# Dilated attention with FP8 gating, then causal attention with mixture of experts

A Trainium2 kernel in Tile, and a series of changes to it. Each change is traced through the code, then its result is given.

The kernel keeps all 8192 token rows in SBUF as `xs` and first loops over 16 segments of 512 tokens, in which TensorE forms scores and products in three PSUM pools while ScalarE, VectorE and GpSimd do the exponentials, normalisations and gating. A routing block then computes two gates and two slots per token, and the generator `dispatch()` scatters normalised tokens into the DRAM tile `disp` while `Attention(es, 0)` runs. A loop over 32 blocks of 512 slots reads `disp`, applies the expert weights and writes `eout`. The outputs of the first batch are then finished, and the other three batches run attention and gather their expert rows from `eout`. The framework derives semaphore waits from the reads and writes of each tile, and it frees a slot only after all accessors of its tile.

## The inputs

The reference program's inputs, by name, type and shape:

~~~text
L0_attn_x: float32 [4, 2048, 256]
L0_attn_Wqkv: float32 [768, 256]
L0_attn_Wout: float32 [256, 256]
L0_ffn_weight_fp8: float32 [256, 256]
L0_ffn_bias: float32 [256]
L0_ffn_input_scale: float32 [1]
L0_ffn_weight_scale: float32 [1]
L1_attn_wq: float32 [256, 256]
L1_attn_bq: float32 [256]
L1_attn_wk: float32 [256, 256]
L1_attn_bk: float32 [256]
L1_attn_wv: float32 [256, 256]
L1_attn_bv: float32 [256]
L1_attn_wo: float32 [256, 256]
L1_attn_bo: float32 [256]
L1_ffn_wg: float32 [256, 8]
L1_ffn_w1: float32 [8, 256, 1024]
L1_ffn_b1: float32 [8, 1024]
L1_ffn_w2: float32 [8, 1024, 256]
L1_ffn_b2: float32 [8, 256]
~~~

## The kernel

This version passes the check below.

~~~python
from contextlib import ExitStack
import numpy as np
import concourse.bass as bass
import concourse.tile as tile
from concourse import mybir
from concourse._compat import with_exitstack
from concourse.masks import make_identity
F32 = mybir.dt.float32
I32 = mybir.dt.int32
AF = mybir.ActivationFunctionType
ALU = mybir.AluOpType
AX = mybir.AxisListType
PSUM = bass.MemoryType.PSUM
DRAM = bass.MemoryType.DRAM
P = 128
B, M, D = 4, 2048, 256
H, HD = 16, 16
NT = B * M // P
TPB = M // P
SEG, DIL = 512, 8
NSEG = B * M // SEG
SPT = SEG // P
KN = SEG // DIL
BLK = 64
E, HID = 8, 1024
CAP = 2 * (B * M // E)
NSLOT = E * CAP
LN_EPS = 1e-5
FP8_MAX = 448.0
SCALE = HD ** -0.5
NEG = -1e30
def bc(ap, shape):
    return ap.to_broadcast(list(shape))
@with_exitstack
def d2_kernel(ctx: ExitStack, tc: tile.TileContext, t: dict):
    nc = tc.nc
    x_d = t["x"].rearrange("b m d -> (b m) d")
    out_d = t["out"].rearrange("b m d -> (b m) d")
    const = ctx.enter_context(tc.tile_pool(name="const", bufs=1))
    dram = ctx.enter_context(tc.tile_pool(name="dram", bufs=1, space=DRAM))
    ps_sc = ctx.enter_context(tc.tile_pool(name="ps_sc", bufs=2, space=PSUM))
    ps_av = ctx.enter_context(tc.tile_pool(name="ps_av", bufs=2, space=PSUM))
    ps_mm = ctx.enter_context(tc.tile_pool(name="ps_mm", bufs=2, space=PSUM))
    def sc_tile():
        return ps_sc.tile([P, 2, 512], F32, tag="sc", name="sc")
    def av_tile():
        return ps_av.tile([P, 512], F32, tag="av", name="av")
    def mm_tile():
        return ps_mm.tile([P, 512], F32, tag="mm", name="mm")
    disp = dram.tile([NSLOT + P, D], F32, tag="disp", name="disp")
    eout = dram.tile([NSLOT, D], F32, tag="eout", name="eout")
    s_hold = dram.tile([M, D], F32, tag="s_hold", name="s_hold")
    xs = []
    for g in range(NSEG):
        xt = const.tile([P, SPT, D], F32, tag=f"x{g}", name=f"x{g}")
        xs.append(xt)
    def load_x(g):
        nc.sync.dma_start(
            out=xs[g], in_=x_d[g * SEG : (g + 1) * SEG, :].rearrange("(a p) d -> p a d", p=P)
        )
    load_x(0)
    def x_tile(T):
        return xs[T // SPT][:, T % SPT, :]
    ident = const.tile([P, P], F32, tag="ident", name="ident")
    make_identity(nc, ident)
    nhalf = const.tile([P, NT], F32, tag="nhalf", name="nhalf")
    nc.gpsimd.memset(nhalf, -0.5)
    mask_q = const.tile([P, 1, P], F32, tag="mask_q", name="mask_q")
    nc.gpsimd.memset(mask_q, 0.0)
    nc.gpsimd.affine_select(
        out=mask_q[:, 0, :], in_=mask_q[:, 0, :], compare_op=ALU.is_ge, fill=NEG,
        base=0, pattern=[[-1, P]], channel_multiplier=1,
    )
    mask_k = const.tile([P, 1, P], F32, tag="mask_k", name="mask_k")
    nc.gpsimd.memset(mask_k, 0.0)
    nc.gpsimd.affine_select(
        out=mask_k[:, 0, :], in_=mask_k[:, 0, :], compare_op=ALU.is_ge, fill=NEG,
        base=0, pattern=[[1, P]], channel_multiplier=-1,
    )
    mean1 = const.tile([P, NT], F32, tag="mean1", name="mean1")
    rstd1 = const.tile([P, NT], F32, tag="rstd1", name="rstd1")
    gates = const.tile([P, 2, NT], F32, tag="gates", name="gates")
    slot_g = const.tile([P, 2, NT], I32, tag="slot_g", name="slot_g")
    slot_s = const.tile([P, 2, NT], I32, tag="slot_s", name="slot_s")
    early = ExitStack()
    logits = early.enter_context(tc.tile_pool(name="early", bufs=1)).tile(
        [P, NT, E], F32, tag="logits", name="logits"
    )
    def load_wT(pool, ap, tag, n=D):
        w = pool.tile([P, 2, n], F32, tag=tag, name=tag)
        nc.scalar.dma_start(out=w, in_=ap.rearrange("(c p) n -> p c n", p=P))
        return w
    def load_row(pool, ap, tag, n):
        w = pool.tile([P, n], F32, tag=tag, name=tag)
        nc.scalar.dma_start(out=w, in_=ap.partition_broadcast(P))
        return w
    def ln_stats(small, g, mean, rstd):
        st = small.tile([P, SPT, 6], F32, tag="bn", name="bn")
        mv = small.tile([P, SPT, 2], F32, tag="mv", name="mv")
        for a in range(SPT):
            nc.vector.bn_stats(st[:, a, :], xs[g][:, a, :])
            nc.vector.bn_aggr(mv[:, a, :], st[:, a, :])
        nc.vector.tensor_copy(mean, mv[:, :, 0])
        ve = small.tile([P, SPT], F32, tag="ve", name="ve")
        nc.vector.tensor_scalar(ve, mv[:, :, 1], LN_EPS, None, ALU.add)
        nc.gpsimd.tensor_tensor(rstd, ve, nhalf[:, :SPT], ALU.pow)
    def normalize(out, T, mean, rstd):
        nc.vector.tensor_scalar(out, x_tile(T), mean, rstd, ALU.subtract, ALU.mult)
    def transpose2(out, in_):
        tp = mm_tile()
        for c in range(2):
            nc.tensor.transpose(tp[:, c * P : (c + 1) * P], in_[:, c * P : (c + 1) * P], ident)
        nc.scalar.copy(out, tp[:, : 2 * P].rearrange("p (c t) -> p c t", c=2))
    def silu(pool, z):
        e = pool.tile([P, D], F32, tag="se", name="se")
        nc.vector.tensor_scalar(e, z, -87.0, None, ALU.max)
        nc.scalar.activation(e, e, AF.Exp, scale=-1.0)
        nc.vector.tensor_scalar(e, e, 1.0, None, ALU.add)
        nc.vector.reciprocal(e, e)
        nc.gpsimd.tensor_tensor(z, z, e, ALU.mult)
    with ExitStack() as l0:
        w0 = l0.enter_context(tc.tile_pool(name="w0", bufs=1))
        p2 = l0.enter_context(tc.tile_pool(name="l0p2", bufs=2))
        p6 = l0.enter_context(tc.tile_pool(name="l0p6", bufs=6))
        small = l0.enter_context(tc.tile_pool(name="l0small", bufs=4))
        wqkv = load_wT(w0, t["WqkvT"], "wqkv", 3 * D)
        load_x(1)
        wout = load_wT(w0, t["WoutT"], "wout")
        w8 = load_wT(w0, t["w8T"], "w8")
        bias = load_row(w0, t["bias"], "bias", D)
        wg = load_wT(w0, t["wg"], "wg", E)
        isc = load_row(w0, t["in_scale"], "isc", 1)
        wsc = load_row(w0, t["w_scale"], "wsc", 1)
        inv_isc = w0.tile([P, 1], F32, tag="inv_isc", name="inv_isc")
        nc.vector.reciprocal(inv_isc, isc)
        nc.vector.tensor_scalar(w8, w8, wsc, isc, ALU.mult, ALU.mult)
        zero = w0.tile([P, NSLOT * D // (NSEG * P)], F32, tag="zero", name="zero")
        nc.gpsimd.memset(zero, 0.0)
        zr = NSLOT // NSEG
        hmask = w0.tile([P, 2], F32, tag="hmask", name="hmask")
        nc.sync.dma_start(out=hmask, in_=t["hmask"])
        dmask = w0.tile([P, 2], F32, tag="dmask", name="dmask")
        nc.sync.dma_start(out=dmask, in_=t["dmask"])
        vbds = []
        for i in range(2):
            v_ = w0.tile([P, 8, 2, HD + 1], F32, tag=f"vbd{i}", name=f"vbd{i}")
            nc.vector.tensor_copy(v_[:, :, :, HD], bc(dmask[:, None, :], [P, 8, 2]))
            vbds.append(v_)
        for g in range(NSEG):
            if g + 2 < NSEG:
                load_x(g + 2)
            nc.sync.dma_start(
                out=disp[g * zr : (g + 1) * zr, :].rearrange("(p a) d -> p (a d)", p=P), in_=zero
            )
            mean = small.tile([P, SPT], F32, tag="mean", name="mean")
            rstd = small.tile([P, SPT], F32, tag="rstd", name="rstd")
            ln_stats(small, g, mean, rstd)
            xn = p2.tile([P, SPT, D], F32, tag="xn", name="xn")
            for a in range(SPT):
                normalize(xn[:, a, :], g * SPT + a, mean[:, a : a + 1], rstd[:, a : a + 1])
            xnT = p2.tile([P, 2, SEG], F32, tag="xnT", name="xnT")
            for c in range(2):
                tp = mm_tile()
                for a in range(SPT):
                    nc.tensor.transpose(
                        tp[:, a * P : (a + 1) * P], xn[:, a, c * P : (c + 1) * P], ident
                    )
                nc.scalar.copy(xnT[:, c, :], tp)
            xdil = p2.tile([P, 2, 2, KN], F32, tag="xdil", name="xdil")
            for u in range(2):
                nc.gpsimd.tensor_copy(xdil[:, :, u, :], xnT[:, :, ::DIL])
            xq = p2.tile([P, 2, SEG], F32, tag="xq", name="xq")
            nc.vector.tensor_scalar(xq, xnT, inv_isc, FP8_MAX, ALU.mult, ALU.min)
            nc.vector.tensor_scalar(xq, xq, -FP8_MAX, None, ALU.max)
            mag = p2.tile([P, 2, SEG], F32, tag="mag", name="mag")
            nc.vector.tensor_scalar(
                mag.bitcast(I32), xq.bitcast(I32), 0x7F800000, None, ALU.bitwise_and
            )
            nc.vector.tensor_scalar(mag, mag, 2.0 ** -6, 1.5 * 2.0 ** 20, ALU.max, ALU.mult)
            nc.gpsimd.tensor_tensor(xq, xq, mag, ALU.add)
            nc.gpsimd.tensor_tensor(xq, xq, mag, ALU.subtract)
            qT = p2.tile([P, 2, SEG], F32, tag="qT", name="qT")
            for ec in range(2):
                pq = mm_tile()
                for c in range(2):
                    nc.tensor.matmul(
                        pq, lhsT=wqkv[:, c, ec * P : (ec + 1) * P], rhs=xnT[:, c, :],
                        start=(c == 0), stop=(c == 1),
                    )
                nc.scalar.mul(qT[:, ec, :], pq, SCALE)
            pk = mm_tile()
            for ec in range(2):
                for c in range(2):
                    nc.tensor.matmul(
                        pk[:, ec * KN : (ec + 1) * KN],
                        lhsT=wqkv[:, c, D + ec * P : D + (ec + 1) * P], rhs=xdil[:, c, 0, :],
                        start=(c == 0), stop=(c == 1),
                    )
            kbd = p2.tile([P, 2, 2, KN], F32, tag="kbd", name="kbd")
            for ec in range(2):
                nc.vector.tensor_tensor(
                    kbd[:, ec, :, :],
                    bc(pk[:, None, ec * KN : (ec + 1) * KN], [P, 2, KN]),
                    bc(hmask[:, :, None], [P, 2, KN]), ALU.mult,
                )
            pv = mm_tile()
            for c in range(2):
                nc.tensor.matmul(
                    pv[:, :D], lhsT=xdil[:, c, :, :].rearrange("p u k -> p (u k)"),
                    rhs=wqkv[:, c, 2 * D : 3 * D], start=(c == 0), stop=(c == 1),
                )
            vbd = vbds[g % 2]
            for u in range(2):
                nc.vector.tensor_scalar(
                    vbd[:, :, u, 0:HD],
                    pv[:, :D].rearrange("p (j u d) -> p j u d", u=2, d=HD)[:, :, u, :],
                    dmask[:, u : u + 1], None, ALU.mult,
                )
            ws = []
            for ec in range(2):
                for jp in range(2):
                    sc = sc_tile()
                    for u in range(2):
                        r0 = 32 * (2 * jp + u)
                        nc.tensor.matmul(
                            sc[:, u, :],
                            lhsT=kbd[r0 : r0 + 32, ec, :, :].rearrange("p u k -> p (u k)"),
                            rhs=qT[r0 : r0 + 32, ec, :], start=True, stop=True,
                        )
                    scv = sc.rearrange("p u (n m) -> p (u n) m", m=BLK)
                    cm = small.tile([P, 2 * SEG // BLK], F32, tag="cm", name="cm")
                    nc.vector.tensor_reduce(cm, scv, AX.X, ALU.max)
                    w = p6.tile([P, 2, SEG], F32, tag="w", name="w")
                    nc.vector.tensor_tensor(
                        w.rearrange("p u (n m) -> p (u n) m", m=BLK), scv,
                        bc(cm[:, :, None], [P, 2 * SEG // BLK, BLK]), ALU.subtract,
                    )
                    nc.scalar.activation(w, w, AF.Exp)
                    ws.append(w)
            for a in range(SPT):
                cols = slice(a * P, (a + 1) * P)
                av = av_tile()
                for j in range(8):
                    nc.tensor.matmul(
                        av[:, j * 34 : (j + 1) * 34], lhsT=ws[j // 2][:, j % 2, cols],
                        rhs=vbd[:, j, :, :].rearrange("p u d -> p (u d)"), start=True, stop=True,
                    )
                avv = av[:, : 8 * 34].rearrange("p (h d) -> p h d", d=HD + 1)
                den = small.tile([P, H], F32, tag="den", name="den")
                nc.vector.tensor_scalar(den, avv[:, :, HD], 1e-10, None, ALU.add)
                nc.vector.reciprocal(den, den)
                y = p2.tile([P, D], F32, tag="y", name="y")
                nc.vector.tensor_tensor(
                    y.rearrange("p (h d) -> p h d", d=HD), avv[:, :, 0:HD],
                    bc(den[:, :, None], [P, H, HD]), ALU.mult,
                )
                yT = p2.tile([P, 2, P], F32, tag="yT", name="yT")
                transpose2(yT, y)
                po = mm_tile()
                for c in range(2):
                    nc.tensor.matmul(
                        po[:, :D], lhsT=yT[:, c, :], rhs=wout[:, c, :],
                        start=(c == 0), stop=(c == 1),
                    )
                for c in range(2):
                    nc.tensor.matmul(
                        po[:, D:], lhsT=xq[:, c, cols], rhs=w8[:, c, :],
                        start=(c == 0), stop=(c == 1),
                    )
                z = p2.tile([P, D], F32, tag="z", name="z")
                nc.vector.tensor_tensor(z, po[:, D:], bias, ALU.add)
                s = p2.tile([P, D], F32, tag="s", name="s")
                nc.scalar.copy(s, po[:, :D])
                silu(p2, z)
                nc.gpsimd.tensor_tensor(s, s, z, ALU.mult)
                xt = x_tile(g * SPT + a)
                nc.gpsimd.tensor_tensor(xt, xt, s, ALU.add)
            ts_ = slice(g * SPT, (g + 1) * SPT)
            ln_stats(small, g, mean1[:, ts_], rstd1[:, ts_])
            xTs = []
            for a in range(SPT):
                T = g * SPT + a
                x1n = p2.tile([P, D], F32, tag="x1n", name="x1n")
                normalize(x1n, T, mean1[:, T : T + 1], rstd1[:, T : T + 1])
                x1nT = p2.tile([P, 2, P], F32, tag="x1nT", name="x1nT", bufs=4)
                transpose2(x1nT, x1n)
                xTs.append(x1nT)
            pl = mm_tile()
            for a in range(SPT):
                for c in range(2):
                    nc.tensor.matmul(
                        pl[:, a * E : (a + 1) * E], lhsT=xTs[a][:, c, :], rhs=wg[:, c, :],
                        start=(c == 0), stop=(c == 1),
                    )
            nc.scalar.copy(logits[:, ts_, :], pl[:, : SPT * E].rearrange("p (a e) -> p a e", e=E))
    with ExitStack() as rt:
        rp = rt.enter_context(tc.tile_pool(name="route", bufs=1))
        FULL = [P, NT, E]
        KJ = 2 * NT
        def rtile(shape, tag):
            return rp.tile(shape, F32, tag=tag, name=tag)
        erev = rtile([P, 1, E], "erev")
        nc.gpsimd.iota(
            erev[:, 0, :], pattern=[[-1, E]], base=E, channel_multiplier=0,
            allow_small_or_imprecise_dtypes=True,
        )
        ecap = rtile([P, 1, E], "ecap")
        nc.gpsimd.iota(
            ecap[:, 0, :], pattern=[[CAP, E]], base=0, channel_multiplier=0,
            allow_small_or_imprecise_dtypes=True,
        )
        trash = rtile([P, 1], "trash")
        nc.gpsimd.iota(
            trash, pattern=[[0, 1]], base=NSLOT, channel_multiplier=1,
            allow_small_or_imprecise_dtypes=True,
        )
        ones = rtile([P, P], "ones")
        nc.gpsimd.memset(ones, 1.0)
        tri = rtile([P, P], "tri")
        nc.gpsimd.affine_select(
            out=tri, in_=ones, compare_op=ALU.is_gt, fill=0.0,
            base=0, pattern=[[1, P]], channel_multiplier=-1,
        )
        sm = rtile(FULL, "sm")
        red = rtile([P, NT], "red")
        nc.vector.tensor_reduce(red, logits, AX.X, ALU.max)
        nc.vector.tensor_tensor(sm, logits, bc(red[:, :, None], FULL), ALU.subtract)
        nc.scalar.activation(sm, sm, AF.Exp)
        nc.vector.tensor_reduce(red, sm, AX.X, ALU.add)
        nc.vector.reciprocal(red, red)
        nc.vector.tensor_tensor(sm, sm, bc(red[:, :, None], FULL), ALU.mult)
        oh = rp.tile([P, 2, NT, E], F32, tag="oh", name="oh")
        key = rtile(FULL, "key")
        kmax = rtile([P, NT], "kmax")
        for k in range(2):
            top = gates[:, k, :]
            nc.vector.tensor_reduce(top, sm, AX.X, ALU.max)
            nc.vector.tensor_tensor(key, sm, bc(top[:, :, None], FULL), ALU.is_equal)
            nc.vector.tensor_tensor(key, key, bc(erev, FULL), ALU.mult)
            nc.vector.tensor_reduce(kmax, key, AX.X, ALU.max)
            nc.vector.tensor_tensor(oh[:, k], key, bc(kmax[:, :, None], FULL), ALU.is_equal)
            if k == 0:
                nc.vector.scalar_tensor_tensor(
                    sm.rearrange("p t e -> p (t e)"), oh[:, 0].rearrange("p t e -> p (t e)"),
                    -2.0, sm.rearrange("p t e -> p (t e)"), ALU.mult, ALU.add,
                )
        nc.vector.tensor_tensor(red, gates[:, 0, :], gates[:, 1, :], ALU.add)
        nc.vector.reciprocal(red, red)
        nc.vector.tensor_tensor(gates, gates, bc(red[:, None, :], [P, 2, NT]), ALU.mult)
        pad = NT * E
        scan = [rtile([P, pad + KJ * E], f"scan{i}") for i in range(2)]
        for s_ in scan:
            nc.vector.memset(s_[:, :pad], 0.0)
        ohf = oh.rearrange("p k t e -> p (k t e)")
        for half in range(2):
            cols = slice(half * 512, (half + 1) * 512)
            pt = mm_tile()
            nc.tensor.matmul(pt, lhsT=ones, rhs=ohf[:, cols], start=True, stop=True)
            nc.scalar.copy(scan[0][:, pad + half * 512 : pad + (half + 1) * 512], pt)
        cur, step = 0, 1
        while step < KJ:
            a_, b_ = scan[cur], scan[1 - cur]
            nc.vector.tensor_tensor(
                b_[:, pad:], a_[:, pad:], a_[:, pad - step * E : pad - step * E + KJ * E], ALU.add
            )
            cur, step = 1 - cur, step * 2
        before = scan[cur][:, pad - E : pad - E + KJ * E]
        place = rtile([P, KJ, E], "place")
        placef = place.rearrange("p j e -> p (j e)")
        for half in range(2):
            cols = slice(half * 512, (half + 1) * 512)
            pw = mm_tile()
            nc.tensor.matmul(pw, lhsT=tri, rhs=ohf[:, cols], start=True, stop=True)
            nc.vector.tensor_tensor(placef[:, cols], pw, before[:, cols], ALU.add)
        nc.vector.tensor_tensor(placef, placef, ohf, ALU.mult)
        loc = rtile([P, KJ], "loc")
        nc.vector.tensor_reduce(loc, place, AX.X, ALU.add)
        nc.vector.tensor_tensor(
            place, oh.rearrange("p k t e -> p (k t) e"), bc(ecap, [P, KJ, E]), ALU.mult
        )
        base = rtile([P, KJ], "base")
        nc.vector.tensor_reduce(base, place, AX.X, ALU.add)
        valid = rtile([P, KJ], "valid")
        nc.vector.tensor_scalar(valid, loc, float(CAP), None, ALU.is_lt)
        nc.vector.tensor_scalar(loc, loc, float(CAP - 1), None, ALU.min)
        nc.vector.tensor_tensor(base, base, loc, ALU.add)
        nc.vector.tensor_copy(slot_g.rearrange("p k t -> p (k t)"), base)
        gf = gates.rearrange("p k t -> p (k t)")
        nc.vector.tensor_tensor(gf, gf, valid, ALU.mult)
        nc.vector.tensor_scalar(base, base, trash, None, ALU.subtract)
        nc.vector.tensor_tensor(base, base, valid, ALU.mult)
        nc.vector.tensor_scalar(base, base, trash, None, ALU.add)
        nc.vector.tensor_copy(slot_s.rearrange("p k t -> p (k t)"), base)
    early.close()
    w1p = ctx.enter_context(tc.tile_pool(name="w1p", bufs=1))
    wqk = load_wT(w1p, t["wqkT"], "wqk", 2 * D)
    wv = load_wT(w1p, t["wvT"], "wv")
    wo = load_wT(w1p, t["woT"], "wo")
    bqk = load_row(w1p, t["bqk"], "bqk", 2 * D)
    bv = load_row(w1p, t["bv"], "bv", D)
    bo = load_row(w1p, t["bo"], "bo", D)
    rope = w1p.tile([P, TPB, 2, HD // 2], F32, tag="rope", name="rope")
    nc.sync.dma_start(out=rope, in_=t["rope"].rearrange("(i p) s f -> p i s f", p=P))
    fp = ctx.enter_context(tc.tile_pool(name="final", bufs=2))
    def dispatch():
        for T in range(NT):
            x1n = fp.tile([P, D], F32, tag="o0", name="x1s", bufs=3)
            normalize(x1n, T, mean1[:, T : T + 1], rstd1[:, T : T + 1])
            for k in range(2):
                nc.gpsimd.indirect_dma_start(
                    out=disp[:, :],
                    out_offset=bass.IndirectOffsetOnAxis(ap=slot_s[:, k, T : T + 1], axis=0),
                    in_=x1n[:, :], in_offset=None,
                )
            yield
    def gather(T):
        os_ = []
        for k in range(2):
            o = fp.tile([P, D], F32, tag=f"o{k}", name=f"o{k}", bufs=3)
            nc.gpsimd.indirect_dma_start(
                out=o[:, :], out_offset=None, in_=eout[:, :],
                in_offset=bass.IndirectOffsetOnAxis(ap=slot_g[:, k, T : T + 1], axis=0),
            )
            os_.append(o)
        return os_
    def finish(T, s, os_):
        z = fp.tile([P, D], F32, tag="fz", name="fz")
        nc.vector.tensor_scalar(z, os_[0], gates[:, 0, T : T + 1], None, ALU.mult)
        nc.vector.scalar_tensor_tensor(z, os_[1], gates[:, 1, T : T + 1], z, ALU.mult, ALU.add)
        silu(fp, z)
        nc.gpsimd.tensor_tensor(z, z, s, ALU.mult)
        nc.gpsimd.tensor_tensor(z, z, x_tile(T), ALU.add)
        nc.sync.dma_start(out=out_d[T * P : (T + 1) * P, :], in_=z)
    class Attention:
        def __init__(self, es, b):
            self.b = b
            self.es = es
            self.keep = es.enter_context(tc.tile_pool(name=f"ak{b}", bufs=1))
            self.p2 = es.enter_context(tc.tile_pool(name=f"ap{b}", bufs=2))
            self.kT = self.keep.tile([P, 4, M], F32, tag="kT", name="kT")
            self.va = []
            for i in range(TPB):
                v_ = self.keep.tile([P, H * (HD + 1) + 15], F32, tag=f"va{i}", name=f"va{i}")
                nc.vector.memset(v_, 1.0)
                self.va.append(v_)
            self.qTb = {}
        def prep(self, qb):
            p2, kT = self.p2, self.kT
            qTb = p2.tile([P, 4, SEG], F32, tag="qTb", name="qTb")
            self.qTb[qb] = qTb
            for r in range(4):
                i = 4 * qb + r
                T = self.b * TPB + i
                x1n = p2.tile([P, D], F32, tag="x1n", name="x1n")
                normalize(x1n, T, mean1[:, T : T + 1], rstd1[:, T : T + 1])
                x1nT = p2.tile([P, 2, P], F32, tag="x1nT", name="x1nT")
                transpose2(x1nT, x1n)
                pqk = mm_tile()
                for c in range(2):
                    nc.tensor.matmul(
                        pqk, lhsT=x1nT[:, c, :], rhs=wqk[:, c, :], start=(c == 0), stop=(c == 1)
                    )
                qk = p2.tile([P, 2 * H, HD // 2, 2], F32, tag="qk", name="qk")
                nc.vector.tensor_tensor(qk.rearrange("p h f s -> p (h f s)"), pqk, bqk, ALU.add)
                pv = mm_tile()
                for c in range(2):
                    nc.tensor.matmul(
                        pv[:, :D], lhsT=x1nT[:, c, :], rhs=wv[:, c, :],
                        start=(c == 0), stop=(c == 1),
                    )
                nc.vector.tensor_tensor(
                    self.va[i][:, : H * (HD + 1)].rearrange("p (h d) -> p h d", d=HD + 1)[:, :, 0:HD],
                    pv[:, :D].rearrange("p (h d) -> p h d", d=HD),
                    bv.rearrange("p (h d) -> p h d", d=HD), ALU.add,
                )
                yield
                shp = [P, 2 * H, HD // 2]
                sin = bc(rope[:, i, 0:1, :], shp)
                cos = bc(rope[:, i, 1:2, :], shp)
                qa = p2.tile([P, H, 32], F32, tag="qa", name="qa")
                ka = p2.tile([P, H, 32], F32, tag="ka", name="ka")
                nc.gpsimd.memset(qa, 0.0)
                nc.gpsimd.memset(ka, 1.0)
                hf = HD // 2
                for lo, f0, f1, op in ((0, cos, sin, ALU.subtract), (hf, sin, cos, ALU.add)):
                    ra = p2.tile(shp, F32, tag="ra", name="ra")
                    rb = p2.tile(shp, F32, tag="rb", name="rb", bufs=1)
                    nc.vector.tensor_tensor(ra, qk[:, :, :, 0], f0, ALU.mult)
                    nc.vector.tensor_tensor(rb, qk[:, :, :, 1], f1, ALU.mult)
                    nc.vector.tensor_tensor(qa[:, :, lo : lo + hf], ra[:, :H], rb[:, :H], op)
                    nc.vector.tensor_tensor(ka[:, :, lo : lo + hf], ra[:, H:], rb[:, H:], op)
                qT = p2.tile([P, 4, P], F32, tag="qT", name="qT")
                self.transpose4(qT, qa)
                self.transpose4(kT[:, :, i * P : (i + 1) * P], ka)
                yield
                mp = p2.tile([P, H, 4], F32, tag="mp", name="mp")
                for pr in range(H // 2):
                    g, j0 = pr // 2, 2 * (pr % 2)
                    for kc in range(qb + 1):
                        w = SEG if kc < qb else (r + 1) * P
                        sc = sc_tile()
                        for u in range(2):
                            r0 = 32 * (j0 + u)
                            nc.tensor.matmul(
                                sc[:, u, :w], lhsT=qT[r0 : r0 + HD, g, :],
                                rhs=kT[r0 : r0 + HD, g, kc * SEG : kc * SEG + w],
                                start=True, stop=True,
                            )
                        if kc == qb:
                            dg = sc[:, :, r * P : w]
                            nc.vector.tensor_tensor(dg, dg, bc(mask_q, [P, 2, P]), ALU.add)
                        nc.vector.tensor_reduce(
                            mp[:, 2 * pr : 2 * pr + 2, kc], sc[:, :, :w], AX.X, ALU.max
                        )
                        yield
                nc.vector.tensor_reduce(qa[:, :, HD], mp[:, :, : qb + 1], AX.X, ALU.max, negate=True)
                self.transpose4(qTb[:, :, r * P : (r + 1) * P], qa)
                yield
        def transpose4(self, out, in_):
            tp = mm_tile()
            for g in range(4):
                nc.tensor.transpose(
                    tp[:, g * P : (g + 1) * P],
                    in_[:, 4 * g : 4 * g + 4, :].rearrange("p h d -> p (h d)"), ident,
                )
            nc.scalar.copy(out, tp.rearrange("p (g t) -> p g t", g=4))
        def attend(self, qb):
            p2, kT, qTb = self.p2, self.kT, self.qTb.pop(qb)
            T0 = self.b * TPB + 4 * qb
            y = p2.tile([P, 4, D], F32, tag="y", name="y", bufs=1)
            n = 4 * qb + 4
            for g in range(4):
                av = av_tile()
                def weigh(kt, pt, c0):
                    for j in range(4):
                        h = 4 * g + j
                        nc.tensor.matmul(
                            av[32 * j : 32 * j + 32, c0:],
                            lhsT=self.va[kt][:, h * (HD + 1) : h * (HD + 1) + 32],
                            rhs=pt[:, j, c0:], start=(kt == 0), stop=(kt == n - 1),
                        )
                late = None
                for kt in range(n):
                    c0 = max(0, kt - 4 * qb) * P
                    pt = p2.tile([P, 4, SEG], F32, tag="pt", name="pt")
                    for pr in range(2):
                        sc = sc_tile()
                        for u in range(2):
                            r0 = 32 * (2 * pr + u)
                            nc.tensor.matmul(
                                sc[:, u, c0:], lhsT=kT[r0 : r0 + HD + 1, g, kt * P : (kt + 1) * P],
                                rhs=qTb[r0 : r0 + HD + 1, g, c0:], start=True, stop=True,
                            )
                        if kt >= 4 * qb:
                            dg = sc[:, :, c0 : c0 + P]
                            nc.vector.tensor_tensor(dg, dg, bc(mask_k, [P, 2, P]), ALU.add)
                        nc.scalar.activation(
                            pt[:, 2 * pr : 2 * pr + 2, c0:], sc[:, :, c0:], AF.Exp, scale=SCALE
                        )
                    if late is not None:
                        weigh(*late)
                    late = (kt, pt, c0)
                    yield
                weigh(*late)
                avs = p2.tile([P, SEG], F32, tag="avs", name="avs", bufs=1)
                nc.scalar.copy(avs, av)
                tp = mm_tile()
                for r in range(4):
                    nc.tensor.transpose(
                        tp[:, r * P : (r + 1) * P], avs[:, r * P : (r + 1) * P], ident
                    )
                tpv = tp.rearrange("p (r h d) -> p r h d", r=4, h=4)
                den = p2.tile([P, 4, 4], F32, tag="den", name="den")
                nc.vector.reciprocal(den, tpv[:, :, :, HD])
                nc.vector.tensor_tensor(
                    y[:, :, g * 4 * HD : (g + 1) * 4 * HD].rearrange("p r (h d) -> p r h d", d=HD),
                    tpv[:, :, :, 0:HD], bc(den[:, :, :, None], [P, 4, 4, HD]), ALU.mult,
                )
                yield
            for r in range(4):
                T = T0 + r
                os_ = gather(T) if self.b else None
                yT = p2.tile([P, 2, P], F32, tag="yT", name="yT")
                transpose2(yT, y[:, r, :])
                po = mm_tile()
                for c in range(2):
                    nc.tensor.matmul(
                        po[:, :D], lhsT=yT[:, c, :], rhs=wo[:, c, :], start=(c == 0), stop=(c == 1)
                    )
                s = fp.tile([P, D], F32, tag="s", name="s")
                nc.vector.tensor_tensor(s, po[:, :D], bo, ALU.add)
                if self.b:
                    finish(T, s, os_)
                else:
                    nc.sync.dma_start(out=s_hold[T * P : (T + 1) * P, :], in_=s)
                yield
        def run(self, side=iter(())):
            for _ in self.prep(0):
                pass
            for qb in range(4):
                one = self.attend(qb)
                if qb == 3:
                    for k, _ in enumerate(one):
                        if k % 2:
                            next(side, None)
                    continue
                two = self.prep(qb + 1)
                n1 = 4 * (4 * qb + 4 + 1) + 4
                n2 = 4 * (3 + 8 * (qb + 2))
                done = 0
                for k in range(n1):
                    next(one, None)
                    if k % 2:
                        next(side, None)
                    while done * n1 < (k + 1) * n2:
                        next(two, None)
                        done += 1
                for gen in (one, two):
                    for _ in gen:
                        pass
            for _ in side:
                pass
    with ExitStack() as es:
        Attention(es, 0).run(dispatch())
    with ExitStack() as mo:
        wp = mo.enter_context(tc.tile_pool(name="mow", bufs=2))
        mp_ = mo.enter_context(tc.tile_pool(name="mop", bufs=2))
        def load_expert(e):
            w1 = wp.tile([P, 2, HID], F32, tag="w1", name="w1")
            nc.scalar.dma_start(out=w1, in_=t["w1"][e].rearrange("(c p) n -> p c n", p=P))
            w2 = wp.tile([P, 8, D], F32, tag="w2", name="w2")
            nc.scalar.dma_start(out=w2, in_=t["w2"][e].rearrange("(c p) n -> p c n", p=P))
            b1 = wp.tile([P, 8], F32, tag="b1", name="b1")
            nc.scalar.dma_start(out=b1, in_=t["b1"][e])
            b2 = wp.tile([P, D], F32, tag="b2", name="b2")
            nc.scalar.dma_start(out=b2, in_=t["b2"][e].partition_broadcast(P))
            return w1, w2, b1, b2
        def load_slots(n):
            xd = mp_.tile([P, 4, D], F32, tag="xd", name="xd", bufs=3)
            nc.sync.dma_start(
                out=xd, in_=disp[n * 512 : (n + 1) * 512, :].rearrange("(a p) d -> p a d", p=P)
            )
            return xd
        NB = NSLOT // 512
        wnext = load_expert(0)
        ahead = [load_slots(0), load_slots(1)]
        for n in range(NB):
            if n % (NB // E) == 0:
                w1, w2, b1, b2 = wnext
                if n // (NB // E) + 1 < E:
                    wnext = load_expert(n // (NB // E) + 1)
            xd = ahead.pop(0)
            if n + 2 < NB:
                ahead.append(load_slots(n + 2))
            xT = mp_.tile([P, 2, 512], F32, tag="xT", name="xT")
            for c in range(2):
                tp = mm_tile()
                for a in range(4):
                    nc.tensor.transpose(
                        tp[:, a * P : (a + 1) * P], xd[:, a, c * P : (c + 1) * P], ident
                    )
                nc.vector.tensor_copy(xT[:, c, :], tp)
            hT = mp_.tile([P, 8, 512], F32, tag="hT", name="hT")
            for hp in range(4):
                ph = sc_tile()
                for u in range(2):
                    hc = 2 * hp + u
                    for c in range(2):
                        nc.tensor.matmul(
                            ph[:, u, :], lhsT=w1[:, c, hc * P : (hc + 1) * P], rhs=xT[:, c, :],
                            start=(c == 0), stop=(c == 1),
                        )
                nc.scalar.activation(
                    hT[:, 2 * hp, :], ph[:, 0, :], AF.Relu, bias=b1[:, 2 * hp : 2 * hp + 1]
                )
                nc.vector.tensor_scalar(
                    hT[:, 2 * hp + 1, :], ph[:, 1, :], b1[:, 2 * hp + 1 : 2 * hp + 2], 0.0,
                    ALU.add, ALU.max,
                )
            ot = mp_.tile([P, 4, D], F32, tag="ot", name="ot")
            for a in range(4):
                po = av_tile()
                for hc in range(8):
                    nc.tensor.matmul(
                        po[:, :D], lhsT=hT[:, hc, a * P : (a + 1) * P], rhs=w2[:, hc, :],
                        start=(hc == 0), stop=(hc == 7),
                    )
                nc.vector.tensor_tensor(ot[:, a, :], po[:, :D], b2, ALU.add)
            nc.sync.dma_start(
                out=eout[n * 512 : (n + 1) * 512, :].rearrange("(a p) d -> p a d", p=P), in_=ot
            )
    for T in range(TPB):
        os_ = gather(T)
        s = fp.tile([P, D], F32, tag="s", name="s")
        nc.sync.dma_start(out=s, in_=s_hold[T * P : (T + 1) * P, :])
        finish(T, s, os_)
    for b in range(1, B):
        with ExitStack() as es:
            Attention(es, b).run()
def _rope_table():
    f = np.float32
    inv = (f(1) / np.power(f(10000), np.arange(0, HD, 2, dtype=f) / f(HD))).astype(f)
    ang = np.arange(M, dtype=f)[:, None] * inv
    return np.stack([np.sin(ang), np.cos(ang)], axis=1).astype(f)
def kernel(**inputs):
    import concourse.bacc as bacc
    from concourse.bass_utils import run_bass_kernel_spmd as run
    a = {k: np.asarray(v) for k, v in inputs.items()}
    row = np.arange(P)
    arrays = {
        "x": a["L0_attn_x"],
        "WqkvT": a["L0_attn_Wqkv"].T,
        "WoutT": a["L0_attn_Wout"].T,
        "w8T": a["L0_ffn_weight_fp8"].T,
        "bias": a["L0_ffn_bias"],
        "in_scale": a["L0_ffn_input_scale"],
        "w_scale": a["L0_ffn_weight_scale"],
        "wqkT": np.concatenate([a["L1_attn_wq"].T, a["L1_attn_wk"].T], axis=1),
        "wvT": a["L1_attn_wv"].T,
        "woT": a["L1_attn_wo"].T,
        "bqk": np.concatenate([a["L1_attn_bq"], a["L1_attn_bk"]]),
        "bv": a["L1_attn_bv"],
        "bo": a["L1_attn_bo"],
        "wg": a["L1_ffn_wg"],
        "w1": a["L1_ffn_w1"],
        "b1": a["L1_ffn_b1"].reshape(E, HID // P, P).transpose(0, 2, 1),
        "w2": a["L1_ffn_w2"],
        "b2": a["L1_ffn_b2"],
        "rope": _rope_table(),
        "hmask": np.stack([(row // HD) % 2 == u for u in range(2)], axis=1).astype(np.float32),
        "dmask": np.stack([row // KN == u for u in range(2)], axis=1).astype(np.float32),
    }
    arrays = {f"in_{k}_dram": np.ascontiguousarray(v) for k, v in arrays.items()}
    nc = bacc.Bacc("TRN2", target_bir_lowering=False, num_devices=1)
    aps = {}
    for name, v in arrays.items():
        dt = mybir.dt.from_np(v.dtype)
        aps[name[3:-5]] = nc.dram_tensor(name, v.shape, dt, kind="ExternalInput").ap()
    aps["out"] = nc.dram_tensor("out_0_dram", (B, M, D), F32, kind="ExternalOutput").ap()
    with tile.TileContext(nc) as tc:
        d2_kernel(tc, aps)
    r = run(nc, [arrays], core_ids=[0])
    return r.results[0]["out_0_dram"]
~~~

## The check

Each version is built for the chip and then run in the instruction-level simulator with its race detector on. The run must end, and the outputs must be finite and agree with the reference within bounds. A version can fail by a data race (a PSUM bank conflict among them), a semaphore race, a deadlock, NaN or inf, wrong values, a read of memory that it has not written, or a refusal by the build. The simulator fills memory that was never written with NaN and refuses most reads of bytes that still belong to an earlier tile. Tile gives a tile its slot at its first write; tiles of one tag take their slots in the order in which the code first writes them, while other ready work may be reordered; a deadlock over slots is found when the kernel is built.

## Change 1, to the kernel above

~~~diff
--- before.py
+++ after.py
@@ -134,9 +134,13 @@
         inv_isc = w0.tile([P, 1], F32, tag="inv_isc", name="inv_isc")
         nc.vector.reciprocal(inv_isc, isc)
         nc.vector.tensor_scalar(w8, w8, wsc, isc, ALU.mult, ALU.mult)
-        zero = w0.tile([P, NSLOT * D // (NSEG * P)], F32, tag="zero", name="zero")
+        zero = w0.tile([P, 2048], F32, tag="zero", name="zero")
         nc.gpsimd.memset(zero, 0.0)
-        zr = NSLOT // NSEG
+        zr = 2048 * P // D
+        for i in range(NSLOT // zr):
+            nc.gpsimd.dma_start(
+                out=disp[i * zr : (i + 1) * zr, :].rearrange("(p a) d -> p (a d)", p=P), in_=zero
+            )
         hmask = w0.tile([P, 2], F32, tag="hmask", name="hmask")
         nc.sync.dma_start(out=hmask, in_=t["hmask"])
         dmask = w0.tile([P, 2], F32, tag="dmask", name="dmask")
@@ -149,9 +153,6 @@
         for g in range(NSEG):
             if g + 2 < NSEG:
                 load_x(g + 2)
-            nc.sync.dma_start(
-                out=disp[g * zr : (g + 1) * zr, :].rearrange("(p a) d -> p (a d)", p=P), in_=zero
-            )
             mean = small.tile([P, SPT], F32, tag="mean", name="mean")
             rstd = small.tile([P, SPT], F32, tag="rstd", name="rstd")
             ln_stats(small, g, mean, rstd)
@@ -277,6 +278,7 @@
                 nc.gpsimd.tensor_tensor(xt, xt, s, ALU.add)
             ts_ = slice(g * SPT, (g + 1) * SPT)
             ln_stats(small, g, mean1[:, ts_], rstd1[:, ts_])
+            pl = mm_tile()
             xTs = []
             for a in range(SPT):
                 T = g * SPT + a
@@ -295,6 +297,7 @@
             nc.scalar.copy(logits[:, ts_, :], pl[:, : SPT * E].rearrange("p (a e) -> p a e", e=E))
     with ExitStack() as rt:
         rp = rt.enter_context(tc.tile_pool(name="route", bufs=1))
+        p4 = rt.enter_context(tc.tile_pool(name="route4", bufs=4))
         FULL = [P, NT, E]
         KJ = 2 * NT
         def rtile(shape, tag):
@@ -391,6 +394,15 @@
         nc.vector.tensor_tensor(base, base, valid, ALU.mult)
         nc.vector.tensor_scalar(base, base, trash, None, ALU.add)
         nc.vector.tensor_copy(slot_s.rearrange("p k t -> p (k t)"), base)
+        for T in range(NT):
+            x1n = p4.tile([P, D], F32, tag="x1n", name="x1n")
+            normalize(x1n, T, mean1[:, T : T + 1], rstd1[:, T : T + 1])
+            for k in range(2):
+                nc.gpsimd.indirect_dma_start(
+                    out=disp[:, :],
+                    out_offset=bass.IndirectOffsetOnAxis(ap=slot_s[:, k, T : T + 1], axis=0),
+                    in_=x1n[:, :], in_offset=None,
+                )
     early.close()
     w1p = ctx.enter_context(tc.tile_pool(name="w1p", bufs=1))
     wqk = load_wT(w1p, t["wqkT"], "wqk", 2 * D)
@@ -402,17 +414,6 @@
     rope = w1p.tile([P, TPB, 2, HD // 2], F32, tag="rope", name="rope")
     nc.sync.dma_start(out=rope, in_=t["rope"].rearrange("(i p) s f -> p i s f", p=P))
     fp = ctx.enter_context(tc.tile_pool(name="final", bufs=2))
-    def dispatch():
-        for T in range(NT):
-            x1n = fp.tile([P, D], F32, tag="o0", name="x1s", bufs=3)
-            normalize(x1n, T, mean1[:, T : T + 1], rstd1[:, T : T + 1])
-            for k in range(2):
-                nc.gpsimd.indirect_dma_start(
-                    out=disp[:, :],
-                    out_offset=bass.IndirectOffsetOnAxis(ap=slot_s[:, k, T : T + 1], axis=0),
-                    in_=x1n[:, :], in_offset=None,
-                )
-            yield
     def gather(T):
         os_ = []
         for k in range(2):
@@ -594,15 +595,14 @@
                 else:
                     nc.sync.dma_start(out=s_hold[T * P : (T + 1) * P, :], in_=s)
                 yield
-        def run(self, side=iter(())):
+        def run(self):
             for _ in self.prep(0):
                 pass
             for qb in range(4):
                 one = self.attend(qb)
                 if qb == 3:
-                    for k, _ in enumerate(one):
-                        if k % 2:
-                            next(side, None)
+                    for _ in one:
+                        pass
                     continue
                 two = self.prep(qb + 1)
                 n1 = 4 * (4 * qb + 4 + 1) + 4
@@ -610,18 +610,14 @@
                 done = 0
                 for k in range(n1):
                     next(one, None)
-                    if k % 2:
-                        next(side, None)
                     while done * n1 < (k + 1) * n2:
                         next(two, None)
                         done += 1
                 for gen in (one, two):
                     for _ in gen:
                         pass
-            for _ in side:
-                pass
     with ExitStack() as es:
-        Attention(es, 0).run(dispatch())
+        Attention(es, 0).run()
     with ExitStack() as mo:
         wp = mo.enter_context(tc.tile_pool(name="mow", bufs=2))
         mp_ = mo.enter_context(tc.tile_pool(name="mop", bufs=2))
~~~

The change issues all zero writes of `disp` up front from the GpSimd queue, moves the `disp` scatter from the `dispatch()` generator into the routing block, and calls `mm_tile()` for `pl` before the transposes. Two things are to be checked: whether `pl` and the `transpose2` tiles obtain their `mm` slots without a cyclic wait, and whether every scatter into `disp` follows the zero writes and the final `slot_s`.

The old `pl = mm_tile()` after the loop over `a` stays and rebinds `pl`, so the tile of the new call is never written. A slot is taken at the first write, so that call occupies nothing. The four `transpose2` tiles of that loop are written first, and `pl` after them by its first matmul. Each `transpose2` tile frees its slot after `nc.scalar.copy(out, tp)`, and the four targets `x1nT` have `bufs=4`, so none of these copies needs a `pl` matmul of its own segment. `pl` then takes one of the two `mm` slots and frees it after the copy to `logits`. No wait closes on itself.

`zr` is 2048 · 128 / 256 = 1024, so 16 writes zero rows 0 to 16383, all that `load_slots` reads. Every scatter names `out=disp[:, :]`, overlaps them all and waits for their semaphores; the Trainium skill ("DMA: Bandwidth & Descriptors") states that the full count means the data has landed. `slot_s` is an operand of each scatter, so its `tensor_copy` precedes it. Each `x1n` slot is freed after both of its scatters.

Verdict: it passes the check.

Result: the version passed the check.

## Change 2, on top of change 1

~~~diff
--- before.py
+++ after.py
@@ -113,8 +113,7 @@
         nc.scalar.copy(out, tp[:, : 2 * P].rearrange("p (c t) -> p c t", c=2))
     def silu(pool, z):
         e = pool.tile([P, D], F32, tag="se", name="se")
-        nc.vector.tensor_scalar(e, z, -87.0, None, ALU.max)
-        nc.scalar.activation(e, e, AF.Exp, scale=-1.0)
+        nc.scalar.activation(e, z, AF.Exp, scale=-1.0)
         nc.vector.tensor_scalar(e, e, 1.0, None, ALU.add)
         nc.vector.reciprocal(e, e)
         nc.gpsimd.tensor_tensor(z, z, e, ALU.mult)
~~~

The change removes the clamp at -87 from `silu`, so that the exponential reads `z` directly and writes `e`. Two things are to be checked: whether `z` leaves `silu` finite and correct for every value that `z` can hold on entry, and whether the activation has read `z` before the GpSimd multiply overwrites it in place.

`z` enters `silu` either as `po[:, D:]` plus `bias` or as the two gated expert rows, a finite value in both cases. The Trainium skill ("ScalarE: Activation LUTs") states that the scale is applied to the input before the function, so `scale=-1.0` on `z` gives exp(-z). For large positive `z` this is 0, the sum is 1 and the product is `z`. For very negative `z`, `e` is a huge number, likely short of +inf here; adding 1 changes nothing, the reciprocal is tiny, and a finite `z` times it is finite and close to zero. The true value z/(1+exp(-z)) is below 1e-36 in magnitude from -89 downwards.

The activation reads `z` and writes `e`. The add reads that `e`, the reciprocal follows on the same tile, and `nc.gpsimd.tensor_tensor(z, z, e, ALU.mult)` reads the reciprocal. Each step is a read of a tracked write and gets a wait, and the write to `z` also waits for the activation as its earlier reader. The old `z` is consumed before it is replaced.

Verdict: it passes the check.

Result: the version passed the check.

## Change 3, on top of change 2

~~~diff
--- before.py
+++ after.py
@@ -82,10 +82,7 @@
     gates = const.tile([P, 2, NT], F32, tag="gates", name="gates")
     slot_g = const.tile([P, 2, NT], I32, tag="slot_g", name="slot_g")
     slot_s = const.tile([P, 2, NT], I32, tag="slot_s", name="slot_s")
-    early = ExitStack()
-    logits = early.enter_context(tc.tile_pool(name="early", bufs=1)).tile(
-        [P, NT, E], F32, tag="logits", name="logits"
-    )
+    logits = const.tile([P, NT, E], F32, tag="logits", name="logits")
     def load_wT(pool, ap, tag, n=D):
         w = pool.tile([P, 2, n], F32, tag=tag, name=tag)
         nc.scalar.dma_start(out=w, in_=ap.rearrange("(c p) n -> p c n", p=P))
@@ -402,7 +399,6 @@
                     out_offset=bass.IndirectOffsetOnAxis(ap=slot_s[:, k, T : T + 1], axis=0),
                     in_=x1n[:, :], in_offset=None,
                 )
-    early.close()
     w1p = ctx.enter_context(tc.tile_pool(name="w1p", bufs=1))
     wqk = load_wT(w1p, t["wqkT"], "wqk", 2 * D)
     wv = load_wT(w1p, t["wvT"], "wv")
@@ -416,7 +412,7 @@
     def gather(T):
         os_ = []
         for k in range(2):
-            o = fp.tile([P, D], F32, tag=f"o{k}", name=f"o{k}", bufs=3)
+            o = fp.tile([P, D], F32, tag=f"o{k}", name=f"o{k}", bufs=4)
             nc.gpsimd.indirect_dma_start(
                 out=o[:, :], out_offset=None, in_=eout[:, :],
                 in_offset=bass.IndirectOffsetOnAxis(ap=slot_g[:, k, T : T + 1], axis=0),
@@ -484,7 +480,7 @@
                 hf = HD // 2
                 for lo, f0, f1, op in ((0, cos, sin, ALU.subtract), (hf, sin, cos, ALU.add)):
                     ra = p2.tile(shp, F32, tag="ra", name="ra")
-                    rb = p2.tile(shp, F32, tag="rb", name="rb", bufs=1)
+                    rb = p2.tile(shp, F32, tag="rb", name="rb")
                     nc.vector.tensor_tensor(ra, qk[:, :, :, 0], f0, ALU.mult)
                     nc.vector.tensor_tensor(rb, qk[:, :, :, 1], f1, ALU.mult)
                     nc.vector.tensor_tensor(qa[:, :, lo : lo + hf], ra[:, :H], rb[:, :H], op)
@@ -562,7 +558,7 @@
                     late = (kt, pt, c0)
                     yield
                 weigh(*late)
-                avs = p2.tile([P, SEG], F32, tag="avs", name="avs", bufs=1)
+                avs = p2.tile([P, SEG], F32, tag="avs", name="avs")
                 nc.scalar.copy(avs, av)
                 tp = mm_tile()
                 for r in range(4):
~~~

The change moves `logits` into the `const` pool, drops the `early` pool, and raises `bufs` to four for `o0` and `o1` and to two for `rb` and `avs`. Two things are to be checked: whether the pools open together during `Attention` fit in the usable SBUF of a partition, and whether each rotating tile's slot is reused only after its last reader.

`Attention(es, 0)` needs five SBUF pools open together. `const` holds 64 KiB of `xs`, 3.75 KiB of small tiles and now 2 KiB of `logits`. `w1p` holds 13 KiB. `final` holds 4 KiB each for `o0` and `o1` and 2 KiB each for `fz`, `se` and `s`, which is 14 KiB. `ak0` holds 32 KiB of `kT` and 16 `va` tiles of 1152 padded bytes, 50 KiB. The sum is 146.75 KiB. The Trainium skill ("SBUF — State Buffer") gives 224 − 16 = 208 KiB usable, so at most 62,720 bytes remain.

`ap0` needs 32 KiB for `qTb` and `pt`, 20 KiB for `qk`, `qa`, `ka`, `qT` and `y`, 10 KiB for `x1n`, `x1nT`, `ra`, `rb` and `yT`, 4 KiB for `avs`, and 640 bytes for `mp` and `den`: 68,224 bytes. It misses by at least 5,504.

Rotation is sound: each new `o0`, `o1`, `rb` or `avs` waits for its slot's last reader, and `logits` never rotates. The allocation of `ap0` stops the build.

Verdict: the build refuses it.

Result: the version was refused by the build.

~~~text
ValueError: Not enough space for pool "ap0" with 66.625 kb per partition, max_allocated=0 in MemoryType.SB. There was 61.09375 kb per partition left
  Pool allocated at kernel.py:435
  line 732, in kernel: d2_kernel(tc, aps)
~~~

## Change 4, on top of change 2

~~~diff
--- before.py
+++ after.py
@@ -484,7 +484,7 @@
                 hf = HD // 2
                 for lo, f0, f1, op in ((0, cos, sin, ALU.subtract), (hf, sin, cos, ALU.add)):
                     ra = p2.tile(shp, F32, tag="ra", name="ra")
-                    rb = p2.tile(shp, F32, tag="rb", name="rb", bufs=1)
+                    rb = p2.tile(shp, F32, tag="rb", name="rb")
                     nc.vector.tensor_tensor(ra, qk[:, :, :, 0], f0, ALU.mult)
                     nc.vector.tensor_tensor(rb, qk[:, :, :, 1], f1, ALU.mult)
                     nc.vector.tensor_tensor(qa[:, :, lo : lo + hf], ra[:, :H], rb[:, :H], op)
~~~

The change removes `bufs=1` from `rb` in `prep`, so that the tag takes the two buffers of its pool `p2`. Two things are to be checked: whether the `Attention` pools, together with `const`, `w1p` and `final`, fit in the usable SBUF of a partition, and whether each `rb` slot is rewritten only after both `qa` and `ka` operations have read it.

`early.close()` returns the space of `logits` before `w1p` opens. At `Attention` the open pools are then `const` with 67.75 KiB, `w1p` with 13 KiB, `final` with 12 KiB and `ak0` with 50 KiB, 142.75 KiB together. Of about 208 KiB usable, about 66,816 bytes remain for `ap0`. One `rb` tile is 32 · 8 · 4 = 1024 bytes, and a second buffer raises `ap0` from 65,152 to 66,176 bytes, which fits with about 640 bytes to spare. The later batches open pools of the same sizes after the earlier ones close, so the same sum holds for them.

Each of the two trips of the loop over `lo` writes one `rb` with `nc.vector.tensor_tensor(rb, qk[:, :, :, 1], f1, ALU.mult)`. It is read by the `qa` operation through `rb[:, :H]` and by the `ka` operation through `rb[:, H:]`, and no `yield` lies between write and reads. A slot is freed only after both readers, so the third `rb` waits for the two reads of the first. No product is overwritten while it is needed.

Verdict: it passes the check.

Result: the version passed the check.

## Change 5, to the kernel above

~~~diff
--- before.py
+++ after.py
@@ -562,7 +562,7 @@
                     late = (kt, pt, c0)
                     yield
                 weigh(*late)
-                avs = p2.tile([P, SEG], F32, tag="avs", name="avs", bufs=1)
+                avs = p2.tile([P, SEG], F32, tag="avs", name="avs")
                 nc.scalar.copy(avs, av)
                 tp = mm_tile()
                 for r in range(4):
~~~

The change removes `bufs=1` from `avs` in `attend`, so that the tag takes the two buffers of its pool `p2`. Two things are to be checked: whether each `avs` slot is rewritten only after the four transposes have read it, and whether the `Attention` pools, together with `const`, `w1p` and `final`, fit in the usable SBUF of a partition.

`nc.scalar.copy(avs, av)` writes an `avs` tile once per `g`, and four `nc.tensor.transpose` calls read it. A slot is released after all four reads, so with two slots the third `avs` waits for the transposes of the first. The rotation is correct.

One `avs` tile is 512 · 4 = 2048 bytes, and the tag now takes two. `ap0` then holds 32 KiB of `qTb` and `pt`, 20 KiB of `qk`, `qa`, `ka`, `qT` and `y`, 8 KiB of `x1n`, `x1nT`, `ra` and `yT`, 1 KiB of `rb`, 4 KiB of `avs`, and 640 bytes of `mp` and `den`: 67,200 bytes.

When `ap0` is opened, `const` holds 67.75 KiB, `w1p` 13 KiB, `final` 12 KiB and `ak0` 50 KiB, where the 16 `va` tiles take 1152 padded bytes each. That is 142.75 KiB of the 208 KiB that remain after the descriptor scratch, which leaves at most 66,816 bytes. `ap0` exceeds even this by 384 bytes. The first `Attention` cannot allocate its second pool, and the build stops there.

Verdict: the build refuses it.

Result: the version was refused by the build.

~~~text
ValueError: Not enough space for pool "ap0" with 65.625 kb per partition, max_allocated=0 in MemoryType.SB. There was 65.09375 kb per partition left
  Pool allocated at kernel.py:439
  line 741, in kernel: d2_kernel(tc, aps)
~~~

## Change 6, to the kernel above

~~~diff
--- before.py
+++ after.py
@@ -113,8 +113,7 @@
         nc.scalar.copy(out, tp[:, : 2 * P].rearrange("p (c t) -> p c t", c=2))
     def silu(pool, z):
         e = pool.tile([P, D], F32, tag="se", name="se")
-        nc.vector.tensor_scalar(e, z, -87.0, None, ALU.max)
-        nc.scalar.activation(e, e, AF.Exp, scale=-1.0)
+        nc.scalar.activation(e, z, AF.Exp, scale=-1.0)
         nc.vector.tensor_scalar(e, e, 1.0, None, ALU.add)
         nc.vector.reciprocal(e, e)
         nc.gpsimd.tensor_tensor(z, z, e, ALU.mult)
@@ -134,9 +133,13 @@
         inv_isc = w0.tile([P, 1], F32, tag="inv_isc", name="inv_isc")
         nc.vector.reciprocal(inv_isc, isc)
         nc.vector.tensor_scalar(w8, w8, wsc, isc, ALU.mult, ALU.mult)
-        zero = w0.tile([P, NSLOT * D // (NSEG * P)], F32, tag="zero", name="zero")
+        zero = w0.tile([P, 2048], F32, tag="zero", name="zero")
         nc.gpsimd.memset(zero, 0.0)
-        zr = NSLOT // NSEG
+        zr = 2048 * P // D
+        for i in range(NSLOT // zr):
+            nc.gpsimd.dma_start(
+                out=disp[i * zr : (i + 1) * zr, :].rearrange("(p a) d -> p (a d)", p=P), in_=zero
+            )
         hmask = w0.tile([P, 2], F32, tag="hmask", name="hmask")
         nc.sync.dma_start(out=hmask, in_=t["hmask"])
         dmask = w0.tile([P, 2], F32, tag="dmask", name="dmask")
~~~

The change removes the clamp from `silu` and adds up-front GpSimd DMAs that zero `disp`, with the zero writes inside the segment loop kept. Two things are to be checked: whether both sets of zero writes cover the rows of `disp` and finish before the scatters of `dispatch()`, and whether `silu` returns finite, correct values for every `z` that reaches it.

`zr` is 2048 · 128 / 256 = 1024 and `zero` has 2048 columns, so each DMA clears 1024 rows. The new loop runs `NSLOT // zr` = 16 times, and the segment loop uses the same `zr` for `g` 0 to 15; each set covers rows 0 to 16383, which is what `load_slots` reads. The GpSimd `memset` of `zero` precedes all 32 reads of it by a tracked wait. The segment writes on `nc.sync` overlap the GpSimd writes and wait for them. Each scatter names `out=disp[:, :]` and stands in `dispatch()`, after both sets in the program, so it waits for the completion semaphores of both. No zero can land on a scattered row.

In `silu`, `z` is finite on entry, and `e` becomes exp(-z). For large positive `z` the factor is 1/(1+0) = 1. For very negative `z` the exponential is huge, likely short of +inf here, and the reciprocal is tiny. The finite `z` times that factor is finite and agrees with z/(1+exp(-z)), which tends to zero there.

Verdict: it passes the check.

Result: the version passed the check.

## Change 7, to the kernel above

~~~diff
--- before.py
+++ after.py
@@ -113,8 +113,7 @@
         nc.scalar.copy(out, tp[:, : 2 * P].rearrange("p (c t) -> p c t", c=2))
     def silu(pool, z):
         e = pool.tile([P, D], F32, tag="se", name="se")
-        nc.vector.tensor_scalar(e, z, -87.0, None, ALU.max)
-        nc.scalar.activation(e, e, AF.Exp, scale=-1.0)
+        nc.scalar.activation(e, z, AF.Exp, scale=-1.0)
         nc.vector.tensor_scalar(e, e, 1.0, None, ALU.add)
         nc.vector.reciprocal(e, e)
         nc.gpsimd.tensor_tensor(z, z, e, ALU.mult)
~~~

The change has `silu` compute the exponential of the negated `z` straight into `e`, without the preceding maximum with -87. Two things are to be checked: whether `e` has a first write that is ordered before the in-place add and reciprocal, and whether the addition, reciprocal and final multiply give the reference value for every result that the exponential can produce.

`nc.scalar.activation(e, z, AF.Exp, scale=-1.0)` is now the first write of `e` and covers all of its 256 columns. The slot comes from a tag with two buffers and is reused only after the GpSimd multiply of an earlier call has read it. The VectorE add reads and writes `e`, so it waits for the ScalarE write; the reciprocal waits for the add, and the multiply for the reciprocal. No byte of `e` is read before it is written.

`z` is finite on both paths: `po[:, D:]` plus `bias` in the segment loop, and two gated rows of `eout` in `finish`. Let E be the exponential of -z. Where E is 0, the factor is 1 and the product is `z`. Where E is an ordinary number, the three operations are z/(1+E), the reference. Where E is near the top of the fp32 range, the reciprocal is at most about 1e-38, and the finite `z` times it is finite and negligible, as the reference is there. The clamp likely guards nothing here, as long as no `z` is so negative that E is +inf.

Verdict: it passes the check.

Result: the version passed the check.
